# A change to a kernel

A Trainium2 kernel in raw Bass. Each change is traced through the code before it is run; then its result is given, and at the end why.

## The inputs

From the reference program:

~~~python
kernel_name = 'mk_conv_seq_d4_conv_nchw64_r4_9de1a8'
~~~

The reference program's inputs, by name, type and shape:

~~~text
x: float32 [8, 16, 64, 64]
L0_conv_ln_w: float32 [16]
L0_conv_ln_b: float32 [16]
L0_conv_w01: float32 [16, 1, 1, 7]
L0_conv_b01: float32 [16]
L0_conv_w11: float32 [16, 1, 1, 11]
L0_conv_b11: float32 [16]
L0_conv_w21: float32 [16, 1, 1, 21]
L0_conv_b21: float32 [16]
L0_conv_w02: float32 [16, 1, 7, 1]
L0_conv_b02: float32 [16]
L0_conv_w12: float32 [16, 1, 11, 1]
L0_conv_b12: float32 [16]
L0_conv_w22: float32 [16, 1, 21, 1]
L0_conv_b22: float32 [16]
L0_conv_proj_w: float32 [16, 16]
L0_conv_proj_b: float32 [16]
L1_conv_gauss_kernel: float32 [9, 9]
L1_conv_w1: float32 [16, 32]
L1_conv_b1: float32 [32]
L1_conv_w2: float32 [32, 1]
L1_conv_b2: float32 [1]
L2_conv_shift1: float32 [1, 16, 1, 1]
L2_conv_shift2: float32 [1, 16, 1, 1]
L2_conv_weight: float32 [16, 16, 3, 3]
L2_conv_w1: float32 [1, 16, 1, 1]
L2_conv_gamma: float32 [16]
L2_conv_beta: float32 [16]
L2_conv_running_mean: float32 [16]
L2_conv_running_var: float32 [16]
L3_conv_gauss_kernel: float32 [9, 9]
L3_conv_w1: float32 [16, 32]
L3_conv_b1: float32 [32]
L3_conv_w2: float32 [32, 1]
L3_conv_b2: float32 [1]
~~~

## The kernel

This version passes the check below. Parts that the changes do not touch are left out, as marked.

~~~python
from contextlib import ExitStack
import numpy as np
import concourse.bass as bass
from concourse import mybir
F32 = mybir.dt.float32
F32R = mybir.dt.float32r
ALU = mybir.AluOpType
ACT = mybir.ActivationFunctionType
P = 128
B, C, H, W = 8, 16, 64, 64
HEADS = 8
CP = C // HEADS
PIX = H * W
BANK = 512
ROWS = BANK // W
CHUNKS = PIX // BANK
PXT = PIX // P
KW = (21, 11, 7)
CENTRE = KW[0] // 2
BAND = H + W - 1
KG = 9
R = KG // 2
BLK = 8
PADDED = H + 2 * R
CB = W // BLK
# ... lines 26 to 31 left out
LN_EPS = 1e-5
L2_EPS_SQ = 1e-24
NORM_EPS = 1e-5
VECS = ["ln_w", "ln_b", "proj_b", "shift1", "shift2", "gamma", "beta", "mean", "var", "w1",
        "g1_b1", "g1_b2", "g3_b1", "g3_b2"]
VEC = {name: i for i, name in enumerate(VECS)}
def spread(ap, shape):
    return ap.broadcast_to(list(shape))
def build(nc, d, band, out):
    keep = ExitStack()
    with keep:
        def sb(stack, name, shape):
            return stack.enter_context(nc.sbuf_tensor(name, shape, F32))
        def sem(name):
            return keep.enter_context(nc.semaphore(name))
        ident = sb(keep, "ident", [P, P])
        vec = sb(keep, "vec", [P, len(VECS)])
        pad_a = sb(keep, "pad_a", [P, PADDED, PADDED])
        ps = keep.enter_context(nc.psum_tensor("ps", [P, 8, BANK], F32))
# ... lines 51 to 56 left out
        with ExitStack() as l0:
            x0 = sb(l0, "x0", [P, PIX])
            xrow = sb(l0, "xrow", [P, HEADS, B, H])
            xcol = sb(l0, "xcol", [P, HEADS, B, W])
            toep = sb(l0, "toep", [P, 2, C, P])
            pair = sb(l0, "pair", [P, P])
            rn = sb(l0, "rn", [P, HEADS * 16])
            beta = sb(l0, "beta_o", [P, 2, HEADS])
            projblk = sb(l0, "projblk", [P, P])
            const_in = sem("const_in")
            x_again = sem("x_again")
            with ExitStack() as ln:
                l0_norm(nc, sem, lambda n, s: sb(ln, n, s), d, ident, vec, pad_a, ps, x0,
                        xrow, xcol, toep, pair, beta, projblk, const_in, later, band, x_again)
            o1c = sb(l0, "o1c", [P, HEADS, B, W])
            o2r = sb(l0, "o2r", [P, HEADS, B, H])
            with ExitStack() as cv:
                l0_conv(nc, sem, lambda n, s: sb(cv, n, s), ident, pair, ps, xrow, xcol, toep, projblk,
                        beta, o1c, o2r, rn)
            attn_c = sb(l0, "attn_c", [P, B, HEADS, W])
            attn_r = sb(l0, "attn_r", [P, B, HEADS, H])
# ... lines 78 to 85 stand in the diff
        norm = sb(keep, "norm", [P, 2])
        wb = keep.enter_context(nc.sbuf_tensor("wb", [P, TAPS, P], F32R))
        with ExitStack() as g:
            negative = sb(g, "negative", [P, TAPS * P])
            raw, raw_in = later["c_weight"]
            wb_ready = sem("wb_ready")
            blur(nc, sem, lambda n, s: sb(g, "g1_" + n, s), "g1", later, ident, vec, ps, pad_a, norm, pad_b, None,
                 beside=lambda dve: binary_weights(dve, raw, negative, wb, raw_in, wb_ready))
        with ExitStack() as c:
            binconv(nc, sem, lambda n, s: sb(c, n, s),
                    lambda n, s: c.enter_context(nc.sbuf_tensor(n, s, F32R)), vec, ps, wb, norm, pad_a, pad_b)
        with ExitStack() as g:
            blur(nc, sem, lambda n, s: sb(g, "g3_" + n, s), "g3", later, ident, vec, ps, pad_b, norm, None, out)
def turned_view(lay):
    return lay[:].rearrange("p n b h -> p (n b h)").rearrange("p (m i) -> p m i", i=32)
# ... lines 101 to 120 stand in the diff
    xc_copied = sem("xc_copied")
    squared = sem("squared")
    bias_mm = sem("bias_mm")
    bias_read = sem("bias_read")
    zeroed = sem("zeroed")
    taps_in = sem("taps_in")
    taps_summed = sem("taps_summed")
    band_out = sem("band_out")
# ... lines 129 to 147 stand in the diff
            xv = d["x"].rearrange("b (n cp) h w -> cp b n (h w)", cp=CP)
            sp.dma_start(centre[:], d["centre"]).then_inc(centre_in, 16)
            for j in range(4):
                cols = slice(j * PIX // 4, (j + 1) * PIX // 4)
                for cp in range(CP):
                    sp.dma_start(x0[64 * cp:64 * cp + 64, cols],
                                 xv[cp].rearrange("b n f -> (b n) f")[:, cols]).then_inc(x_in[j], 16)
            sp.wait_ge(taps_summed, 2)
            sp.dma_start(band, taps[:, 0, :]).then_inc(band_out, 16)
            sp.wait_ge(band_out, 16)
            for t in range(2):
                for k in range(2):
                    src = bass.AP(tensor=band.tensor, offset=t * C * BAND, ap=[[1, W], [BAND, C], [1, W]])
                    part = slice(64 * k, 64 * k + 64) if t == 0 else slice(k, P, 2)
                    sp.dma_start(windows[part, t], src).then_inc(windows_in, 16)
            for name, (t, arrived) in later.items():
                sp.dma_start(t[:], d[name]).then_inc(arrived, 16)
            sp.wait_ge(centred, CHUNKS)
            sp.dma_start(x0[:], d["x"].rearrange("b c h w -> (b c) (h w)")).then_inc(x_again, 16)
        @block.gpsimd
        def _(pool):
            pool.memset(pad_a[:], 0.0).then_inc(zeroed, 1)
            pool.wait_ge(windows_in, 16 * 4)
            pool.wait_ge(const_in, 16 * CONSTS)
            pool.tensor_tensor(toep[:, 0].rearrange("p c (k w) -> p c k w", k=2),
                               spread(windows[:, 0, :, ::-1].unsqueeze(2), [P, C, 2, W]),
                               spread(mask[:, 0].unsqueeze(1).unsqueeze(3), [P, C, 2, W]), ALU.mult)\
                .then_inc(toep_ready, 1)
            pool.tensor_tensor(toep[:, 1].rearrange("p c (h k) -> p c h k", k=2),
                               spread(windows[:, 1, :, ::-1].unsqueeze(3), [P, C, H, 2]),
                               spread(mask[:, 1].unsqueeze(1).unsqueeze(1), [P, C, H, 2]), ALU.mult)\
                .then_inc(toep_ready, 1)
        @block.tensor
        def _(pe):
            pe.wait_ge(centre_in, 16)
            for j in range(CHUNKS):
                if j % 2 == 0:
# ... lines 185 to 226 stand in the diff
        def turned_out(lay, g):
# ... lines 228 to 266 stand in the diff
                    dve.wait_ge(taps_summed, 1)
                dve.tensor_tensor(taps[:, 0], taps[:, 0], taps[:, k], ALU.add).then_inc(taps_summed, 1)
            for j in range(CHUNKS):
                dve.wait_ge(centred, j + 1)
                dve.tensor_copy(xc[:, j * BANK:(j + 1) * BANK], ps[:, j, :]).then_inc(xc_copied, 1)
# ... lines 272 to 299 stand in the diff
    ssum = sb("ssum", [P, 4, HEADS, B])
    nsq = sb("nsq", [P, HEADS, 4, HALF])
    root = sb("root", [P, HEADS * 16])
    lay = (xrow, xcol)
    def channels(t, n):
        return turned_view(lay[t]).rearrange("p (c b n) i -> p n c b i", c=CP, b=B)[:, n]
    conv_mm = sem("conv_mm")
    conv_v = sem("conv_v")
    conv_s = sem("conv_s")
    turn_mm = sem("turn_mm")
    turn_v = sem("turn_v")
    turn_s = sem("turn_s")
    proj_mm = sem("proj_mm")
    proj_out = sem("proj_out")
    squared = sem("q_squared")
    summed = sem("summed")
    nsq_mm = sem("nsq_mm")
    nsq_ready = sem("nsq_ready")
    norm_ready = sem("norm_ready")
    rn_ready = sem("rn_ready")
    JOBS = 2 * CHUNKS
    TENSORS = ((xrow, 2, 0, 0), (o1c, 1, 0, 1), (xcol, 0, 1, 0), (o2r, 3, 1, 1))
# ... lines 322 to 326 left out
    with nc.Block() as block:
        @block.tensor
        def _(pe):
            for j in range(JOBS):
                t, n = divmod(j, HEADS)
                if j >= 4:
                    wait_evacuated(pe, j - 4, conv_v, conv_s)
                for cp in range(CP):
                    mm = pe.matmul(ps[:, j % 4, 256 * cp:256 * cp + 256], toep[:, t, CP * n + cp, :],
                                   channels(t, n)[:, cp], start=True, stop=True)
                mm.then_inc(conv_mm, 1)
            for j in range(JOBS):
                t, g = divmod(j, CHUNKS)
                if g == 0:
                    wait_evacuated(pe, (t + 1) * HEADS - 1, conv_v, conv_s)
# ... lines 342 to 345 left out
                for i in range(4):
                    mm = pe.transpose(ps[:, j % 4, P * i:P * i + P], turned_view(lay[t])[:, :, 4 * g + i], ident[:])
                mm.then_inc(turn_mm, 1)
            for i, (_, _, t, inner) in enumerate(TENSORS):
                planes = img[t][:] if inner == 0 else img[t][:].rearrange("p h w -> p w h")
                for g in range(CHUNKS):
                    j = CHUNKS * i + g
# ... lines 353 to 358 left out
                    for hh in range(ROWS):
                        for cp in range(CP):
                            mm = pe.matmul(ps[64 * cp:64 * cp + 64, j % 4, 64 * hh:64 * hh + 64],
                                           planes[:, ROWS * g + hh], projblk[:, 64 * cp:64 * cp + 64],
                                           start=True, stop=True)
                    mm.then_inc(proj_mm, 1)
            pe.wait_ge(summed, 4 * HEADS)
            pe.matmul(ps[:, NORM_BANK, 0:4 * HEADS * B], pair[:], ssum[:].rearrange("p t m b -> p (t m b)"),
                      start=True, stop=True).then_inc(nsq_mm, 1)
        def evacuate(eng, copy, odd, on_conv, on_turn):
            for j in range(odd, JOBS, 2):
                t, n = divmod(j, HEADS)
                eng.wait_ge(conv_mm, j + 1)
                copy(channels(t, n), ps[:, j % 4, :].rearrange("p (c b i) -> p c b i", c=CP, b=B))\
                    .then_inc(on_conv, 1)
            for j in range(odd, JOBS, 2):
                t, g = divmod(j, CHUNKS)
                eng.wait_ge(turn_mm, j + 1)
                if t == 0:
                    copy(img[t][:, ROWS * g:ROWS * g + ROWS, :].rearrange("p r c -> p (r c)"),
                         ps[:, j % 4, :]).then_inc(on_turn, 1)
                else:
                    copy(img[t][:].rearrange("p (k i) h -> p i k h", k=2)[:, 4 * g:4 * g + 4],
                         ps[:, j % 4, :].rearrange("p (i h k) -> p i k h", i=4, k=2)).then_inc(on_turn, 1)
        @block.scalar
        def _(act):
            evacuate(act, act.copy, 1, conv_s, turn_s)
            for i in range(len(TENSORS)):
                act.wait_ge(proj_out, CHUNKS * (i + 1))
                for m in range(HEADS):
                    if HEADS * i + m >= 4:
                        act.wait_ge(summed, HEADS * i + m - 3)
                    act.activation(sqs[:, m % 4, :], TENSORS[i][0][:, m].rearrange("p b h -> p (b h)"),
                                   ACT.Square).then_inc(squared, 1)
            act.wait_ge(nsq_ready, CP)
            act.activation(root[:], nsq[:].rearrange("p m t k -> p (m t k)"), ACT.Sqrt).then_inc(norm_ready, 1)
        @block.vector
        def _(dve):
            evacuate(dve, dve.tensor_copy, 0, conv_v, turn_v)
            def row_sums(i, m):
                dve.wait_ge(squared, HEADS * i + m + 1)
                dve.tensor_reduce(ssum[:, TENSORS[i][1], m, :], sqs[:, m % 4, :].rearrange("p (b h) -> p b h", b=B),
                                  mybir.AxisListType.X, ALU.add).then_inc(summed, 1)
            for i, (dst, _, t, _) in enumerate(TENSORS):
                for g in range(CHUNKS):
                    dve.wait_ge(proj_mm, CHUNKS * i + g + 1)
                    dve.tensor_tensor(dst[:, :, :, ROWS * g:ROWS * g + ROWS].rearrange("p m b h -> p h m b"),
                                      ps[:, g % 4, :].rearrange("p (h b m) -> p h m b", h=ROWS, b=B),
                                      spread(beta[:, t, :].unsqueeze(1).unsqueeze(3), [P, ROWS, HEADS, B]),
                                      ALU.add).then_inc(proj_out, 1)
                    if i > 0:
                        row_sums(i - 1, g)
            for m in range(HEADS):
                row_sums(3, m)
            dve.wait_ge(nsq_mm, 1)
            for odd in range(2):
                part = slice(64 * odd, 64 * odd + 64)
                sums = ps[part, NORM_BANK, 0:4 * HEADS * B].rearrange("p (t m k o) -> p o m t k", t=4, m=HEADS, o=2)
                dve.tensor_scalar(nsq[part], sums[:, odd], L2_EPS_SQ, None, ALU.max).then_inc(nsq_ready, 1)
            dve.wait_ge(norm_ready, 1)
            dve.reciprocal(rn[:], root[:]).then_inc(rn_ready, 1)
def l0_attention(nc, sem, sb, ident, ps, o1r, o1c, o2c, o2r, rn, attn_c, attn_r, after):
    q1 = [sb(f"q1{s}", [P, B, H]) for s in range(2)]
    q2 = [sb(f"q2{s}", [P, B, W]) for s in range(2)]
    k1 = sb("k1", [P, B, H])
    k2 = sb("k2", [P, B, W])
# ... lines 425 to 427 left out
    V = H + 1
# ... lines 429 to 441 left out
    QUAD = [(64 * cp, 64 * cp + 64) for cp in range(CP)]
    NORM, SCORE, OUT = (0, 1), (2, 3), ((4, 5), (6, 7))
# ... lines 444 to 448 left out
    def head(lay, m):
        return lay[:, bass.ds(m, 1)].rearrange("p o b h -> p (o b h)")
    def flat(t):
        return t[:].rearrange("p b h -> p (b h)")
    def spread_norms(pe, m, s, pair):
        if pair == 0:
            pe.wait_ge(rn_head, m + 1)
        for t in (2 * pair, 2 * pair + 1):
            if not (is0(m) and pair == 0):
                pe.wait_ge(unit, 4 * m + t - 1)
            for k in range(4):
                tr = pe.transpose(ps[:, NORM[t % 2], P * k:P * k + P],
                                  spread(rnh[s][:, 4 * t + k:4 * t + k + 1], [P, P]), ident[:])
            tr.then_inc(rn_spread, 1)
    def scores(pe, m, s):
        for t, (q, k) in enumerate(((q1[s], k1), (q2[s], k2))):
            pe.wait_ge(unit, 4 * m + 2 * t + 2)
            for b in range(B):
                for lo, hi in QUAD:
                    mm = pe.matmul(ps[lo:hi, SCORE[t], 64 * b:64 * b + 64], k[:, b, :], q[:, b, :],
                                   start=True, stop=True)
            mm.then_inc(score_mm, 1)
    def outputs(pe, m, s, t):
# ... lines 472 to 475 left out
        for first in range(2):
            for b0 in range(B // 2):
                for i, (b, bank) in enumerate(((b0, OUT[t][0]), (b0 + 4, OUT[t][1]))):
                    lo, hi = QUAD[first ^ i]
                    mm = pe.matmul(ps[lo:hi, bank, V * b0:V * b0 + V], e[t][lo:hi, b, :],
                                   v[s][t][lo:hi, b, :], start=True, stop=True)
        mm.then_inc(av_mm, 1)
# ... lines 483 to 488 left out
    def values(act, m, s):
        for t, src in enumerate((o1c, o2r)):
            if not (isinstance(m, int) and m < 2):
                act.wait_ge(av_mm, 2 * (m - 2) + t + 1)
            act.copy(v[s][t][:, :, 0:H], head(src, m).rearrange("p (b h) -> p b h", b=B)).then_inc(v_head, 1)
# ... lines 494 to 499 left out
    def normalise(dve, m, s, pair):
        dst = ((q1[s], k1), (q2[s], k2))[pair]
        src = ((o2r, o1r), (o1c, o2c))[pair]
        if not (isinstance(m, int) and m < 2):
            dve.wait_ge(attn_out, 2 * (m - 2) + 2)
        for i in range(2):
            t = 2 * pair + i
            dve.wait_ge(rn_spread, 4 * m + t + 1)
            dve.tensor_tensor(flat(dst[i]), head(src[i], m), ps[:, NORM[i], :], ALU.mult).then_inc(unit, 1)
    def finish(dve, m, s, t):
# ... lines 510 to 513 left out
        dve.reciprocal(rz[t][:].rearrange("p (k b) -> p k b", k=2), sums[:, :, :, H]).then_inc(rz_ready, 1)
# ... lines 515 to 517 left out
        dve.tensor_tensor(mean[t][:].rearrange("p (k b) h -> p k b h", k=2), sums[:, :, :, 0:H],
                          spread(rz[t][:].rearrange("p (k b) -> p k b", k=2).unsqueeze(3), [P, 2, HALF, H]),
# ... lines 520 to 522 left out
        dve.tensor_tensor(dst, mean[t][:], (q2, q1)[t][s][:], ALU.add).then_inc(attn_out, 1)
# ... lines 524 to 535 left out
    def heads_of(eng, head_steps):
# ... lines 537 to 541 left out
        for m in range(HEADS - 2, HEADS):
            head_steps(eng, m, m % 2, m + 1 < HEADS)
    def wait_attention(eng, t):
        eng.wait_ge(unit, 4 * HEADS)
        eng.wait_ge(attn_out, 2 * HEADS - 1 + t)
# ... lines 547 to 572 left out
            heads_of(pool, pool_head)
def l0_out(sem, sb, vec, ps, x0, x_again, attn_c, attn_r, out_weights, pad, turned):
    bias2 = sb("bias2", [P, 1])
    cols_turned = sem("o_cols_turned")
    rows_turned = sem("o_rows_turned")
    projected = sem("o_projected")
    added = sem("o_added")
    bias2_ready = sem("o_bias2")
    outblk, outblk_in = out_weights
    turned_c, turned_r = turned
    columns = attn_c[:].rearrange("p (q b) n w -> p q w (b n)", q=2)
    rows = attn_r[:].rearrange("p (q b) n h -> p q h (b n)", q=2)
    HALF_H, HALF_W, STRIP = H // 2, W // 2, 16
    def corner(g):
        strip, right = divmod(g, 2)
        return STRIP * strip, HALF_W * right, strip // 2, right
    def on_tensor(pe, wait_attention):
        def project(g):
            top, left, low, right = corner(g)
# ... lines 592 to 598 stand in the diff
                               turned_r[:, q, top:top + STRIP, :], start=False, stop=True)
            mm.then_inc(projected, 1)
        pe.wait_ge(outblk_in, 16)
        pe.wait_ge(cols_turned, 2 * 4)
        for g in range(CHUNKS):
            if g % 2 == 0:
                pe.wait_ge(rows_turned, 2 * (g // 2) + 2)
            project(g)
    def on_scalar(act, wait_attention):
        wait_attention(act, 0)
    def on_vector(dve, wait_attention):
        pb = vec[:, VEC["proj_b"]:VEC["proj_b"] + 1]
        dve.tensor_tensor(bias2[:], pb, pb, ALU.add).then_inc(bias2_ready, 1)
        dve.wait_ge(bias2_ready, 1)
        wait_attention(dve, 1)
# ... lines 614 to 620 stand in the diff
            dve.scalar_tensor_tensor(
                out=pad[:, R + top:R + top + STRIP, R + left:R + left + HALF_W],
                in0=ps[:, g, :].rearrange("p (h w) -> p h w", w=HALF_W), scalar=bias2[:, 0:1],
                in1=x0[:].rearrange("p (h w) -> p h w", w=W)[:, top:top + STRIP, left:left + HALF_W],
                op0=ALU.add, op1=ALU.add).then_inc(added, 1)
        dve.wait_ge(x_again, 16)
        for j in range(4):
            for q in range(2):
                part = slice(STRIP * j, STRIP * j + STRIP)
                dve.transpose(turned_r[:, q, part], rows[:, q, part]).then_inc(rows_turned, 1)
            if j > 0:
                add(2 * j - 2)
                add(2 * j - 1)
        add(CHUNKS - 2)
        add(CHUNKS - 1)
    return on_tensor, on_scalar, on_vector
def blur(nc, sem_, sb, tag, later, ident, vec, ps, pad, norm, to_clear, out, beside=None):
    def sem(name):
        return sem_(f"{tag}_{name}")
# ... lines 640 to 644 left out
    xt = [sb(f"xt{s}", [P, CB, B, 2 * C]) for s in range(2)]
# ... lines 646 to 650 left out
    num = [sb(f"num{s}", [P, BANK]) for s in range(2)]
    rz = sb("rzb", [P, 4, HALF])
    mix = sb("mix", [P, 4, B, C])
    stats = sb("stats", [P, RB, 6])
    mv = sb("mv", [P, 2])
    std = sb("stdb", [P, 2])
    shift = sb("shift", [P, 1])
    result = sb("result", [P, PIX]) if out is not None else None
# ... lines 659 to 680 left out
    rooted = sem("rooted")
    finished = [sem(f"finished{k}") for k in range(2)]
    stored = sem("stored")
    O_BANK, NT_BANK, XT_BANK, MLP_BANK = 4, 5, 6, 7
    def is0(r):
        return isinstance(r, int) and r == 0
    def pe_hidden(pe, r, i):
# ... lines 688 to 693 left out
        rows = bass.ds(BLK * r + R, BLK)
        pe.matmul(ps[:, MLP_BANK, :], w1[:, i, :], pad[:, rows, R:R + W],
                  start=True, stop=True).then_inc(hid_mm, 1)
    def pe_ks(pe, r):
        pe.wait_ge(hid_out, 2 * r + 2)
        for i in range(2):
            for k in range(4):
                px = hid[i][:, 2 * k:2 * k + 2].rearrange("p t r c -> p (t r c)")
                mm = pe.matmul(ps[32 * k:32 * k + 32, MLP_BANK, 0:P], w2[:, i, :], px,
                               start=(i == 0), stop=(i == 1))
        mm.then_inc(ks_mm, 1)
    def pe_ks_turn(pe, r):
        pe.wait_ge(small, 4 * r + 1)
        pe.transpose(ps[:, MLP_BANK, P:2 * P], relu[:], ident[:]).then_inc(ks_turned, 1)
    def pe_xt(pe, g, s, k):
        bank = (XT_BANK, MLP_BANK)[k]
# ... lines 710 to 715 left out
        for j in range(4):
            cb = 4 * k + j
            tr = pe.transpose(ps[:, bank, P * j:P * j + P],
                              tile[s][:, cb].rearrange("p r c -> p (r c)"), ident[:])
        tr.then_inc(xt_mm, 1)
    def pe_spread(pe, r, s, u):
# ... lines 722 to 725 left out
        for k in range(4):
            tr = pe.transpose(ps[:, u % 4, P * k:P * k + P], spread(scl[s][:, k, u:u + 1], [P, P]),
                              ident[:])
        tr.then_inc(scl_spread, 1)
    def pe_blur(pe, r, s, i, part):
        if part == 0:
# ... lines 732 to 735 left out
        for cb in range(4 * part, 4 * part + 4):
            for t in range(2):
                for j in range(HALF):
                    b = HALF * i + j
                    mm = pe.matmul(ps[32 * j:32 * j + 32, O_BANK, 64 * cb:64 * cb + 64],
                                   xt[(s + t) % 2][:, cb, b, :], wgt[s][b][:, t, cb, :],
                                   start=(t == 0), stop=(t == 1))
        if part == 1:
            mm.then_inc(blurred, 1)
    def pe_turn(pe, r, i):
# ... lines 746 to 750 left out
        for k in range(4):
            tr = pe.transpose(ps[:, NT_BANK, P * k:P * k + P], num[i][:, P * k:P * k + P], ident[:])
        tr.then_inc(num_turned, 1)
    def pe_low(pe, r):
        pe.wait_ge(mixed, 2 * r + 2)
        for k in range(4):
            px = mix[:, k].rearrange("p b c -> p (b c)")
            tr = pe.transpose(ps[:, NT_BANK, P * k:P * k + P], px, ident[:])
        tr.then_inc(low_mm, 1)
    def pe_row(pe, r, s, do):
        for u in range(B):
# ... lines 762 to 766 left out
            if u < 2 and do.first:
                pe_hidden(pe, 1, u)
            if u == (2 if do.first else 0) and do.next:
# ... lines 770 to 773 left out
            if u == (3 if do.first else 2) and do.next:
# ... lines 775 to 794 left out
    def act_hidden(act, r, i):
# ... lines 796 to 798 left out
        act.activation(hid[i][:].rearrange("p k r c -> p r k c"),
                       ps[:, MLP_BANK, :].rearrange("p (r k c) -> p r k c", r=BLK, k=CB), ACT.Relu,
                       bias=vec[:, VEC[tag + "_b1"]:VEC[tag + "_b1"] + 1], scale=1.0).then_inc(hid_out, 1)
    def act_xt(act, g, s, k):
# ... lines 803 to 805 left out
        act.copy(xt[s][:, 4 * k:4 * k + 4, :, 0:C],
# ... lines 807 to 811 left out
    def act_num(act, r, i):
# ... lines 813 to 815 left out
        act.copy(num[i][:], ps[:, O_BANK, :]).then_inc(num_out, 1)
# ... lines 817 to 834 left out
    def dve_small(dve, r, s, k):
        flat = scl[s][:].rearrange("p k b -> p (k b)")
        if k == 0:
# ... lines 838 to 840 left out
            dve.tensor_scalar(relu[:], ps[:, MLP_BANK, 0:P], vec[:, VEC[tag + "_b2"]:VEC[tag + "_b2"] + 1],
                              0.0, ALU.add, ALU.max).then_inc(small, 1)
            return
        dve.wait_ge(small, 4 * r + k)
        if k == 1:
            dve.wait_ge(ks_turned, r + 1)
            ks = ps[:, MLP_BANK, P:2 * P].rearrange("p (k m) -> p k m", k=4)[:, :, 0:B]
            dve.tensor_scalar(sm[0][:].rearrange("p (k b) -> p k b", k=4), ks, 20.0, 1.0, ALU.mult, ALU.add).then_inc(small, 1)
        if k == 2:
            dve.tensor_tensor(sm[1][:], sm[0][:], sm[0][:], ALU.mult).then_inc(small, 1)
        if k == 3:
            dve.reciprocal(flat, sm[1][:]).then_inc(small, 1)
# ... lines 853 to 860 left out
    def dve_mix(dve, r, i):
        nt = ps[:, NT_BANK, :].rearrange("p (k b m) -> p k b m", k=4, b=HALF)
        dve.wait_ge(num_turned, 2 * r + i + 1)
        dve.reciprocal(rz[:], nt[:, :, :, C]).then_inc(rz_ready, 1)
# ... lines 865 to 867 left out
        dve.tensor_tensor(mix[:, :, HALF * i:HALF * i + HALF, :], nt[:, :, :, 0:C],
                          spread(rz[:].unsqueeze(3), [P, 4, HALF, C]), ALU.mult).then_inc(mixed, 1)
    def dve_enhance(dve, r):
        dve.wait_ge(low_mm, r + 1)
        rows = pad[:, bass.ds(BLK * r + R, BLK), R:R + W].rearrange("p r (k c) -> p r k c", c=BLK)
        low = ps[:, NT_BANK, :].rearrange("p (k r c) -> p r k c", k=CB, r=BLK)
        dve.tensor_tensor(rows, rows, low, ALU.add).then_inc(enhanced, 1)
    def dve_stats(dve, r):
        dve.wait_ge(enhanced, r + 1)
        dve.bn_stats(stats[:, bass.ds(r, 1), :].rearrange("p o s -> p (o s)"),
                     pad[:, bass.ds(BLK * r + R, BLK), R:R + W]).then_inc(stat, 1)
# ... lines 879 to 909 left out
    with nc.Block() as block:
# ... lines 911 to 919 left out
        def _(pool):
# ... lines 921 to 929 left out
            for s in range(2):
                pool.memset(xt[s][:, :, :, C:2 * C], 0.0).then_inc(const_ready, 1)
            pool.wait_ge(const_ready, 2)
            for s in range(2):
                pool.memset(xt[s][:, :, :, C:C + 1], 1.0).then_inc(const_ready, 1)
# ... lines 935 to 956 left out
        def _(act):
# ... lines 958 to 963 left out
            act.activation(std[:, 1:2], std[:, 0:1], ACT.Sqrt).then_inc(rooted, 1)
            if out is not None:
                act.wait_ge(tail, 5)
                for j in range(1, 4, 2):
                    rows, dst = quarter(j)
                    act.activation(dst, rows, ACT.Identity, bias=shift[:, 0:1], scale=norm[:, 1:2])\
                        .then_inc(finished[1], 1)
        @block.vector
        def _(dve):
            for a in arrived:
                dve.wait_ge(a, 16)
            dve.scalar_tensor_tensor(out=gband[:].rearrange("p t m -> p (t m)"),
                                     in0=gband_in[:].rearrange("p t m -> p (t m)"), scalar=-4.5,
                                     in1=gmask[:].rearrange("p t m -> p (t m)"),
                                     op0=ALU.mult, op1=ALU.add).then_inc(band_ready, 1)
# ... lines 979 to 987 left out
            dve.tensor_scalar(std[:, 0:1], mv[:, 1:2], NORM_EPS, None, ALU.add).then_inc(tail, 1)
            dve.wait_ge(rooted, 1)
            dve.reciprocal(norm[:, 1:2], std[:, 1:2]).then_inc(tail, 1)
            dve.tensor_copy(norm[:, 0:1], mv[:, 0:1]).then_inc(tail, 1)
            if out is not None:
# ... lines 993 to 995 left out
                for j in range(0, 4, 2):
                    rows, dst = quarter(j)
                    dve.tensor_scalar(dst, rows, norm[:, 0:1], norm[:, 1:2], ALU.subtract, ALU.mult)\
# ... lines 999 to 1005 left out
def binconv(nc, sem_, sb, sbr, vec, ps, wb, norm, pad, pad_to):
    def sem(name):
        return sem_("c_" + name)
# ... lines 1009 to 1015 left out
    shift_map = sb("shift_map", [P, ROWS + 2, W])
    bn = sb("bn", [P, 4])
    resid = [sb(f"resid{s}", [P, ROWS, W]) for s in range(2)]
    lin = [sb(f"lin{s}", [P, ROWS, W]) for s in range(2)]
    bn_step = sem("bn_step")
    rooted = sem("rooted")
    normed = sem("normed")
# ... lines 1023 to 1030 left out
    col = lambda name: vec[:, VEC[name]:VEC[name] + 1]
    TAP_BANK = 7
    def piece_rows(g):
        return (0 if g == 0 else ROWS * g + 2), ROWS * g + ROWS + 2
    def piece(t, g, off=0):
        first, last = piece_rows(g)
        return t[:, off + first:off + last, off:off + HALO]
    def fresh(g):
        first, last = max(0, piece_rows(g)[0] - 1), min(H, piece_rows(g)[1] - 1)
        return pad[:, R + first:R + last, R:R + W]
    def chunk(t, g):
        return t[:, R + ROWS * g:R + ROWS * g + ROWS, R:R + W]
    with nc.Block() as block:
        @block.tensor
        def _(pe):
            for g in range(CHUNKS):
# ... lines 1047 to 1050 left out
                for t in range(TAPS):
                    dh, dw = t // 3, t % 3
                    for part in (high, rest):
                        mm = pe.matmul(ps[:, g % 4, :], wb[:, t, :],
                                       part[:, ROWS * g + dh:ROWS * g + dh + ROWS, dw:dw + W],
                                       start=(k == 0), stop=(k == 2 * TAPS - 1))
                        k += 1
                mm.then_inc(conv_mm, 1)
                if g == 0:
                    for t in range(TAPS):
                        mm = pe.matmul(ps[:, TAP_BANK, 2 * t:2 * t + 2], wb[:, t, :].bitcast(F32),
                                       vec[:, VEC["shift1"]:VEC["shift1"] + 2], start=True, stop=True)
                    mm.then_inc(tap_mm, 1)
        @block.scalar
        def _(act):
            for g in range(CHUNKS):
                act.wait_ge(normed, g + 1)
                act.copy(piece(high, g), piece(pad, g, R - 1)).then_inc(rounded, 1)
                if g == 1:
                    act.wait_ge(bn_step, 1)
                    act.activation(bn[:, 3:4], bn[:, 2:3], ACT.Sqrt).then_inc(rooted, 1)
        @block.vector
        def _(dve):
            def normalise(g):
                dve.tensor_scalar(fresh(g), fresh(g), norm[:, 0:1], norm[:, 1:2], ALU.subtract, ALU.mult)\
                    .then_inc(normed, 1)
            def rest_of(g):
                dve.wait_ge(rounded, g + 1)
                dve.tensor_tensor(piece(rest, g), piece(pad, g, R - 1), piece(high, g).bitcast(F32),
                                  ALU.subtract).then_inc(split, 1)
            dve.tensor_scalar(bn[:, 2:3], col("var"), NORM_EPS, None, ALU.add).then_inc(bn_step, 1)
# ... lines 1082 to 1086 left out
            dve.wait_ge(rooted, 1)
            dve.reciprocal(bn[:, 1:2], bn[:, 3:4]).then_inc(bn_step, 1)
# ... lines 1089 to 1092 left out
            dve.scalar_tensor_tensor(out=bn[:, 1:2], in0=col("w1"), scalar=1.0, in1=bn[:, 0:1],
                                     op0=ALU.add, op1=ALU.mult).then_inc(bn_step, 1)
# ... lines 1095 to 1100 left out
            dve.scalar_tensor_tensor(out=tapk[:].rearrange("p r c -> p (r c)"), in0=taps[:, 1],
                                     scalar=col("w1"), in1=tap1[:], op0=ALU.mult, op1=ALU.add)\
                .then_inc(map_step, 1)
            step = 2
            for src, dst in ((lambda i: tapk[:, :, i], lambda i: colk[:, :, i]),
                             (lambda i: colk[:, i, :], lambda i: edge[:, i, :])):
                dve.wait_ge(map_step, step)
                dve.tensor_tensor(dst(0), src(1), src(2), ALU.add).then_inc(map_step, 1)
                dve.tensor_tensor(dst(2), src(0), src(1), ALU.add).then_inc(map_step, 1)
                dve.wait_ge(map_step, step + 2)
                dve.tensor_tensor(dst(1), dst(2), src(2), ALU.add).then_inc(map_step, 1)
# ... lines 1112 to 1115 left out
            dve.tensor_scalar(ef, ef, bn[:, 0:1], bn[:, 2:3], ALU.mult, ALU.add).then_inc(map_step, 1)
            dve.wait_ge(map_step, step + 1)
            first = step + 1
            for rows, cls in ((slice(0, 1), 0), (slice(1, ROWS + 1), 1), (slice(ROWS + 1, ROWS + 2), 2)):
                n = rows.stop - rows.start
                for cols, ccls in ((slice(0, 1), 0), (slice(1, W - 1), 1), (slice(W - 1, W), 2)):
                    dve.tensor_copy(shift_map[:, rows, cols],
                                    spread(edge[:, cls:cls + 1, ccls:ccls + 1], [P, n, cols.stop - cols.start]))\
                        .then_inc(map_step, 1)
            for g in range(CHUNKS):
                if g + 3 < CHUNKS:
                    normalise(g + 3)
                if g + 2 < CHUNKS:
                    rest_of(g + 2)
                if g == 0:
                    dve.wait_ge(map_step, first + 9)
                if g >= 2:
                    dve.wait_ge(lin_ready, g - 1)
                at = 0 if g == 0 else 2 if g == CHUNKS - 1 else 1
                dve.tensor_tensor(resid[g % 2][:], chunk(pad, g), shift_map[:, at:at + ROWS], ALU.add)\
                    .then_inc(resid_ready, 1)
                dve.wait_ge(resid_ready, g + 1)
                dve.wait_ge(conv_mm, g + 1)
                if g >= 2:
                    dve.wait_ge(clipped, g - 1)
                dve.scalar_tensor_tensor(out=lin[g % 2][:].rearrange("p r w -> p (r w)"), in0=ps[:, g % 4, :],
                                         scalar=bn[:, 1:2], in1=resid[g % 2][:].rearrange("p r w -> p (r w)"),
                                         op0=ALU.mult, op1=ALU.add).then_inc(lin_ready, 1)
                dve.wait_ge(lin_ready, g + 1)
                dve.tensor_scalar(chunk(pad_to, g), lin[g % 2][:], 1.0, -1.0, ALU.min, ALU.max)\
                    .then_inc(clipped, 1)
def shape_constants():
    ident = np.eye(P, dtype=np.float32)
# ... lines 1149 to 1155 stand in the diff
    v = (qj[:, None, None] - pc[None, None, :]) + 0 * u
    inside = (u >= 0) & (u < KG) & (v >= 0) & (v < KG)
    gmask = np.where(inside, 0.0, OFF_BAND).astype(np.float32)
# ... lines 1159 to 1165 stand in the diff
    part = np.arange(P)
    plane_cp, plane_b, plane_n = part // 64, (part // HEADS) % B, part % HEADS
    chan = CP * plane_n + plane_cp
    own_b, own_c = np.divmod(part, C)
    f = {k: np.asarray(x) for k, x in i.items()}
    a["x"] = f["x"]
    vec = np.zeros((P, len(VECS)), np.float32)
    for name, src in (("ln_w", "L0_conv_ln_w"), ("ln_b", "L0_conv_ln_b"), ("proj_b", "L0_conv_proj_b"),
                      ("shift1", "L2_conv_shift1"), ("shift2", "L2_conv_shift2"),
                      ("gamma", "L2_conv_gamma"), ("beta", "L2_conv_beta"),
                      ("mean", "L2_conv_running_mean"), ("var", "L2_conv_running_var"),
                      ("w1", "L2_conv_w1")):
        vec[:, VEC[name]] = f[src].reshape(C)[chan if name.startswith("ln") else own_c]
    for tag, lay in (("g1", "L1_conv_"), ("g3", "L3_conv_")):
        vec[:, VEC[tag + "_b1"]] = f[lay + "b1"][part % HIDDEN]
        vec[:, VEC[tag + "_b2"]] = f[lay + "b2"][0]
        w1 = np.zeros((P, 2, HALF, HIDDEN), np.float32)
        w1[part, own_b // HALF, own_b % HALF] = f[lay + "w1"][own_c]
        a[tag + "_w1"] = w1.reshape(P, 2, P)
        w2 = np.zeros((P, 2, 32), np.float32)
        for i in range(2):
            w2[part, i, HALF * i + part // HIDDEN] = f[lay + "w2"][part % HIDDEN, 0]
        a[tag + "_w2"] = w2
        g = np.zeros((P, 2, BLK * BLK), np.float32)
        g[inside] = f[lay + "gauss_kernel"][u[inside], v[inside]]
        a[tag + "_gband"] = g
    a["vec"] = vec
    taps = np.zeros((2, len(KW), C, BAND), np.float32)
    for t in range(2):
        for k, width in enumerate(KW):
            first = W - 1 - width // 2
            taps[t, k, :, first:first + width] = f[f"L0_conv_w{2 - k}{t + 1}"].reshape(C, width)
    a["taps"] = taps.transpose(0, 2, 1, 3).reshape(2 * C, len(KW), BAND)
    one = np.ones(1, np.float32)
    a["bias_lhs"] = np.stack([np.concatenate([f["L0_conv_b" + k + str(t)] for k in "210"] + [one])
                              for t in (1, 2)], 1)
    pw = f["L0_conv_proj_w"]
    a["bias_rhs"] = np.concatenate([pw.T] * 3 + [f["L0_conv_proj_b"][None]])
    same = plane_b[:, None] == plane_b[None, :]
    ii, oo = np.nonzero(same)
    blk = np.zeros((P, P), np.float32)
    blk[ii, oo] = pw[chan[oo], chan[ii]]
    a["projblk"] = blk
    outblk = np.zeros((CP, 2, 32, 2, HALF, C), np.float32)
    for cp in range(CP):
        for k in range(2):
            for q in range(32):
                outblk[cp, k, q, k, q // HEADS] = pw[:, CP * (q % HEADS) + cp]
    a["outblk"] = outblk.reshape(P, 2, 64)
    ii, oo = np.nonzero(own_b[:, None] == own_b[None, :])
    wt = f["L2_conv_weight"].reshape(C, C, 9)
    cw = np.zeros((P, 9, P), np.float32)
    cw[ii, :, oo] = wt[own_c[oo], own_c[ii]]
    a["c_weight"] = cw.reshape(P, 9 * P)
    return {k: np.ascontiguousarray(x) for k, x in a.items()}
def kernel(**inputs):
# ... lines 1222 to 1226 left out
    out = nc.dram_tensor("out", (B, C, H, W), F32, kind="ExternalOutput").ap()
    band = nc.dram_tensor("band", (2 * C, BAND), F32, kind="Internal").ap()
# ... lines 1229 to 1231 left out
~~~

## The check

Each version is built for the chip and then run in the instruction-level simulator with its race detector on. The run must end, and the outputs must be finite and agree with the reference within bounds. A version can fail by a data race, a semaphore race, a deadlock, NaN or inf, wrong values, a read of memory that it has not written, or a refusal by the build. The simulator fills memory that was never written with NaN and refuses most reads of bytes that still belong to an earlier tile.

## Change 1, to the kernel above

~~~diff
--- before.py
+++ after.py
@@ -78,8 +78,8 @@
             with ExitStack() as hd:
                 after = l0_out(sem, lambda n, s: sb(hd, n, s), vec, ps, x0, x_again, attn_c, attn_r,
                                later["outblk"], pad_a,
-                               [t[:].rearrange("p n b h -> p (n b h)").rearrange("p (q a l) -> p q a l", q=2, l=32)
-                                for t in (xrow, xcol)])
+                               [t[:].rearrange("p n b h -> p (n b h)").rearrange("p (q a l) -> p q a l", q=2, l=l)
+                                for t, l in ((xrow, W), (xcol, W // 2))])
                 l0_attention(nc, sem, lambda n, s: sb(hd, n, s), ident, ps,
                              xrow, o1c, xcol, o2r, rn, attn_c, attn_r, after)
         pad_b = sb(keep, "pad_b", [P, PADDED, PADDED])
@@ -101,20 +101,20 @@
 def l0_norm(nc, sem, sb, d, ident, vec, pad_a, ps, x0, xrow, xcol, toep, pair, beta,
             projblk, const_in, later, band, x_again):
     centre = sb("centre", [P, P])
-    meansel = sb("meansel", [P, 32])
-    var_row = sb("var_row", [P, 2 * BANK])
+    meansel = sb("meansel", [P, 4, 32])
+    planesel = sb("planesel", [P, 4, P])
+    eps = sb("eps", [P, 1])
     taps = sb("taps", [2 * C, len(KW), BAND])
     windows = sb("windows", [P, 2, C, W])
     mask = sb("mask", [P, 2, 2])
     nb = len(KW) * C + 1
+    PIECE = PIX // 16
     bias_lhs = sb("bias_lhs", [nb, 2])
     bias_rhs = sb("bias_rhs", [nb, C])
     xc = sb("xc", [P, PIX])
     sq = sb("sq", [P, PIX])
-    var = sb("var", [P, PXT * B])
-    std = sb("std", [P, PXT * B])
-    rstd = sb("rstd", [P, PXT, B])
-    wide = sb("wide", [P, PXT, CP, B, HEADS])
+    std = sb("std", [P, PIECE])
+    rstd = sb("rstd", [P, PIECE])
     x_in = [sem(f"x_in{j}") for j in range(4)]
     centre_in = sem("centre_in")
     centred = sem("centred")
@@ -129,19 +129,21 @@
     windows_in = sem("windows_in")
     toep_ready = sem("toep_ready")
     var_mm = sem("var_mm")
-    var_out = [sem(f"var_out{a}") for a in range(2)]
-    var_turned = sem("var_turned")
-    eps_added = sem("eps_added")
+    eps_set = sem("eps_set")
     rooted = sem("rooted")
     rstd_ready = sem("rstd_ready")
-    rstd_wide = [sem(f"rstd_wide{cp}") for cp in range(CP)]
     rstd_spread = sem("rstd_spread")
     scaled = sem("scaled")
     normed = sem("normed")
     turned = sem("turned")
     evac_v = sem("evac_v")
     evac_s = sem("evac_s")
-    CONSTS = 8
+    CONSTS = 6
+    meansel_in = sem("meansel_in")
+    planesel_in = sem("planesel_in")
+    ident_in = sem("ident_in")
+    VAR_BANK, BIAS_BANK = 7, 6
+    ORDER = (0, 2, 4, 6, 1, 3, 5, 7)
     with nc.Block() as block:
         @block.sync
         def _(sp):
@@ -185,42 +187,45 @@
                     pe.wait_ge(x_in[j // 2], 32)
                 pe.matmul(ps[:, j, :], centre[:], x0[:, j * BANK:(j + 1) * BANK],
                           start=True, stop=True).then_inc(centred, 1)
+            def average(q):
+                for c in range(4):
+                    piece = 4 * q + c
+                    if c % 2 == 0:
+                        pe.wait_ge(squared, piece // 2 + 1)
+                    mm = pe.matmul(ps[32 * q:32 * q + 32, VAR_BANK, 0:PIECE], meansel[:, c, :],
+                                   sq[:, PIECE * piece:PIECE * piece + PIECE], start=(c == 0), stop=(c == 3))
+                if q == 3:
+                    mm.then_inc(var_mm, 1)
+            pe.wait_ge(meansel_in, 16)
+            pe.wait_ge(xc_copied, 8)
+            for q in range(3):
+                average(q)
             pe.wait_ge(const_in, 16 * CONSTS)
-            pe.wait_ge(xc_copied, 5)
             for t in range(2):
-                mm = pe.matmul(ps[:, 4, C * t:C * t + C], spread(bias_lhs[:, t:t + 1], [nb, P]),
+                mm = pe.matmul(ps[:, BIAS_BANK, C * t:C * t + C], spread(bias_lhs[:, t:t + 1], [nb, P]),
                                bias_rhs[:], start=True, stop=True)
             mm.then_inc(bias_mm, 1)
-            for a in range(2):
-                pe.wait_ge(xc_copied, 6 + a)
-                for q in range(4):
-                    pe.wait_ge(squared, 4 * a + q + 1)
-                    mm = pe.matmul(ps[32 * q:32 * q + 32, 5 + a, :], meansel[:],
-                                   sq[:, BANK * (4 * a + q):BANK * (4 * a + q + 1)], start=True, stop=True)
-                mm.then_inc(var_mm, 1)
-            for a in range(2):
-                pe.wait_ge(xc_copied, 1 + a)
-                pe.wait_ge(var_out[a], 1)
+            average(3)
+            pe.wait_ge(planesel_in, 16)
+            pe.wait_ge(bias_read, 4)
+            for h in range(2):
+                pe.wait_ge(rstd_ready, h + 1)
                 for c in range(4):
-                    tr = pe.transpose(ps[:, a, P * c:P * c + P], var_row[:, BANK * a + P * c:BANK * a + P * c + P],
-                                      ident[:])
-                tr.then_inc(var_turned, 1)
-            pe.wait_ge(bias_read, 4)
-            for t in range(PXT):
-                if t % 4 == 0:
-                    for cp in range(CP):
-                        pe.wait_ge(rstd_wide[cp], t // 4 + 1)
-                tr = pe.transpose(ps[:, t // 4, P * (t % 4):P * (t % 4) + P],
-                                  wide[:, t].rearrange("p c b n -> p (c b n)"), ident[:])
-                if t % 4 == 3:
-                    tr.then_inc(rstd_spread, 1)
+                    for q in range(4):
+                        rows = slice(32 * q, 32 * q + 32)
+                        at = slice(h * PIECE // 2, (h + 1) * PIECE // 2)
+                        mm = pe.matmul(ps[:, 2 * q + c // 2, :].rearrange("p (s f) -> p s f", s=2)[:, c % 2, at],
+                                       planesel[rows, c, :], rstd[rows, at], start=True, stop=True)
+                    if h == 1 and c % 2 == 1:
+                        mm.then_inc(rstd_spread, 1)
+            pe.wait_ge(ident_in, 16)
             for base, lines in ((0, sq[:].rearrange("p (i m) -> p i m", m=P)),
                                 (CHUNKS, sq[:].rearrange("p (m i) -> p i m", m=P))):
-                for g in range(CHUNKS):
+                for k, g in enumerate(ORDER):
                     if base == 0:
-                        pe.wait_ge(normed, g + 1)
+                        pe.wait_ge(normed, k + 1)
                     else:
-                        pe.wait_ge(evac_s if g % 2 else evac_v, g // 2 + 1)
+                        pe.wait_ge(evac_s if k % 2 else evac_v, k // 2 + 1)
                     for i in range(4):
                         tr = pe.transpose(ps[:, g, P * i:P * i + P], lines[:, 4 * g + i], ident[:])
                     tr.then_inc(turned, 1)
@@ -228,39 +233,37 @@
             return turned_view(lay)[:, :, 4 * g:4 * g + 4].rearrange("p m i -> p i m")
         def turned_in(g):
             return ps[:, g, :].rearrange("p (i m) -> p i m", m=P)
-        def widen(copy, j, cp):
-            tiles = slice(4 * j, 4 * j + 4)
-            copy(wide[:, tiles, cp], spread(rstd[:, tiles, :].unsqueeze(3), [P, 4, B, HEADS]))\
-                .then_inc(rstd_wide[cp], 1)
         @block.scalar
         def _(act):
             act.dma_start(taps[:], d["taps"]).then_inc(taps_in, 16)
-            for t, name in ((meansel, "meansel"), (ident, "ident"), (vec, "vec"), (bias_lhs, "bias_lhs"),
+            act.dma_start(meansel[:], d["meansel"]).then_inc(meansel_in, 16)
+            act.dma_start(planesel[:], d["planesel"]).then_inc(planesel_in, 16)
+            act.dma_start(ident[:], d["ident"]).then_inc(ident_in, 16)
+            for t, name in ((vec, "vec"), (bias_lhs, "bias_lhs"),
                             (bias_rhs, "bias_rhs"), (pair, "pair"), (mask, "mask"), (projblk, "projblk")):
                 act.dma_start(t[:], d[name]).then_inc(const_in, 16)
-            act.wait_ge(const_in, 16 * CONSTS)
             for j in range(CHUNKS):
                 act.wait_ge(xc_copied, j + 1)
-                act.activation(sq[:, j * BANK:(j + 1) * BANK], xc[:, j * BANK:(j + 1) * BANK],
-                               ACT.Square).then_inc(squared, 1)
-            act.wait_ge(var_mm, 2)
-            act.copy(var_row[:, BANK:2 * BANK], ps[:, 6, :]).then_inc(var_out[1], 1)
-            act.wait_ge(eps_added, 2)
-            act.activation(std[:], var[:], ACT.Sqrt).then_inc(rooted, 1)
-            act.wait_ge(rstd_ready, 1)
-            for j in range(CHUNKS):
-                widen(act.copy, j, 1)
-            for j in range(CHUNKS):
-                act.wait_ge(scaled, j + 1)
+                act.activation(sq[:, j * BANK:(j + 1) * BANK], xc[:, j * BANK:(j + 1) * BANK], ACT.Square)\
+                    .then_inc(squared, 1)
+            act.wait_ge(eps_set, 1)
+            act.wait_ge(var_mm, 1)
+            for h in range(2):
+                part = slice(h * PIECE // 2, (h + 1) * PIECE // 2)
+                act.activation(std[:, part], ps[:, VAR_BANK, part], ACT.Sqrt, bias=eps[:, 0:1], scale=1.0).then_inc(rooted, 1)
+            act.wait_ge(const_in, 16 * CONSTS)
+            for k, j in enumerate(ORDER):
+                act.wait_ge(scaled, k + 1)
                 act.activation(sq[:, j * BANK:(j + 1) * BANK], xc[:, j * BANK:(j + 1) * BANK],
                                ACT.Identity, bias=vec[:, VEC["ln_b"]:VEC["ln_b"] + 1],
                                scale=vec[:, VEC["ln_w"]:VEC["ln_w"] + 1]).then_inc(normed, 1)
             for lay, base in ((xrow, 0), (xcol, CHUNKS)):
-                for g in range(1, CHUNKS, 2):
-                    act.wait_ge(turned, base + g + 1)
-                    act.copy(turned_out(lay, g), turned_in(g)).then_inc(evac_s, 1)
+                for k in range(1, CHUNKS, 2):
+                    act.wait_ge(turned, base + k + 1)
+                    act.copy(turned_out(lay, ORDER[k]), turned_in(ORDER[k])).then_inc(evac_s, 1)
         @block.vector
         def _(dve):
+            dve.memset(eps[:], LN_EPS).then_inc(eps_set, 1)
             dve.wait_ge(taps_in, 16)
             for k in (1, 2):
                 if k == 2:
@@ -272,28 +275,20 @@
             dve.wait_ge(bias_mm, 1)
             for t in range(2):
                 for cp in range(CP):
-                    src = ps[64 * cp:64 * cp + 64, 4, C * t:C * t + C].rearrange("p (n c) -> p c n", c=CP)
+                    src = ps[64 * cp:64 * cp + 64, BIAS_BANK, C * t:C * t + C].rearrange("p (n c) -> p c n", c=CP)
                     dve.tensor_copy(beta[64 * cp:64 * cp + 64, t, :], src[:, cp, :]).then_inc(bias_read, 1)
-            dve.wait_ge(var_mm, 1)
-            dve.tensor_copy(var_row[:, 0:BANK], ps[:, 5, :]).then_inc(var_out[0], 1)
-            for a in range(2):
-                dve.wait_ge(var_turned, a + 1)
-                tiles = ps[:, a, :].rearrange("p (c q m) -> p q c m", c=4, q=4)[:, :, :, 0:B]
-                dve.tensor_scalar(var[:].rearrange("p (a q c b) -> p a q c b", a=2, q=4, c=4)[:, a], tiles,
-                                  LN_EPS, None, ALU.add).then_inc(eps_added, 1)
-            dve.wait_ge(rooted, 1)
-            dve.reciprocal(rstd[:].rearrange("p t b -> p (t b)"), std[:]).then_inc(rstd_ready, 1)
-            dve.wait_ge(rstd_ready, 1)
-            for j in range(CHUNKS):
-                widen(dve.tensor_copy, j, 0)
-            for j in range(CHUNKS):
-                dve.wait_ge(rstd_spread, j + 1)
+            for h in range(2):
+                part = slice(h * PIECE // 2, (h + 1) * PIECE // 2)
+                dve.wait_ge(rooted, h + 1)
+                dve.reciprocal(rstd[:, part], std[:, part]).then_inc(rstd_ready, 1)
+            for k, j in enumerate(ORDER):
+                dve.wait_ge(rstd_spread, k // 4 + 1)
                 dve.tensor_tensor(xc[:, j * BANK:(j + 1) * BANK], xc[:, j * BANK:(j + 1) * BANK],
                                   ps[:, j, :], ALU.mult).then_inc(scaled, 1)
             for lay, base in ((xrow, 0), (xcol, CHUNKS)):
-                for g in range(0, CHUNKS, 2):
-                    dve.wait_ge(turned, base + g + 1)
-                    dve.tensor_copy(turned_out(lay, g), turned_in(g)).then_inc(evac_v, 1)
+                for k in range(0, CHUNKS, 2):
+                    dve.wait_ge(turned, base + k + 1)
+                    dve.tensor_copy(turned_out(lay, ORDER[k]), turned_in(ORDER[k])).then_inc(evac_v, 1)
 def l0_conv(nc, sem, sb, ident, pair, ps, xrow, xcol, toep, projblk, beta, o1c, o2r, rn):
     img = [sb(f"conv_img{t}", [P, H, W]) for t in range(2)]
     sqs = sb("sqs", [P, 4, BANK])
@@ -592,7 +587,7 @@
             first = top - HALF_H * low
             for q in range(2):
                 pe.matmul(ps[64 * q:64 * q + 64, g, :], outblk[:, low, :],
-                          turned_c[:, q, left:left + HALF_W, first:first + STRIP].rearrange("p w h -> p h w"),
+                          turned_c[:, q, first:first + STRIP, left:left + HALF_W],
                           start=True, stop=False)
             for q in range(2):
                 mm = pe.matmul(ps[64 * q:64 * q + 64, g, :], outblk[:, right, :],
@@ -614,7 +609,8 @@
         for j in range(4):
             for q in range(2):
                 part = slice(STRIP * j, STRIP * j + STRIP)
-                dve.transpose(turned_c[:, q, part], columns[:, q, part]).then_inc(cols_turned, 1)
+                dve.transpose(turned_c[:, q, :, part].rearrange("p h w -> p w h"), columns[:, q, part])\
+                    .then_inc(cols_turned, 1)
         def add(g):
             top, left, low, right = corner(g)
             dve.wait_ge(projected, g + 1)
@@ -1149,7 +1145,9 @@
     plane_b = (np.arange(P) // HEADS) % B
     same = plane_b[:, None] == plane_b[None, :]
     centre = (ident - same / C).astype(np.float32)
-    meansel = ((plane_b[:, None] == np.arange(32)) / C).astype(np.float32)
+    row_c, row_b = np.divmod(np.arange(32), B)
+    meansel = ((plane_b[:, None, None] == row_b) & (row_c == np.arange(4)[:, None])).astype(np.float32) / C
+    planesel = np.tile((meansel.transpose(2, 1, 0) > 0).astype(np.float32), (4, 1, 1))
     qi, qj = np.divmod(np.arange(P), QC)
     pr, pc = np.divmod(np.arange(BLK * BLK), BLK)
     u = qi[:, None, None] + BLK * np.arange(2)[None, :, None] - pr[None, None, :]
@@ -1159,7 +1157,7 @@
     bits = np.stack([np.arange(P) // 64, np.arange(P) % 2], 1)
     mask = (bits[:, :, None] == np.arange(2)).astype(np.float32)
     pair = np.tile(np.eye(64, dtype=np.float32), (CP, CP))
-    return {"ident": ident, "centre": centre, "meansel": meansel,
+    return {"ident": ident, "centre": centre, "meansel": meansel, "planesel": planesel,
             "pair": pair, "mask": mask, "gmask": gmask}, (u, v, inside)
 def lay_out(i):
     a, (u, v, inside) = shape_constants()
~~~

### Trace

1. Hunks in order.
- `build`: `turned` views become xrow with l=64 and xcol with l=32.
- `l0_norm` buffers: `meansel` [P,4,32], `planesel` [P,4,P], `eps` [P,1], `std` and `rstd` [P,256]. `var_row`, `var` and `wide` go.
- Semaphores: `eps_set`, `meansel_in`, `planesel_in`, `ident_in` come. `var_out`, `var_turned`, `eps_added`, `rstd_wide` go. CONSTS is 6, VAR_BANK 7, BIAS_BANK 6, ORDER even banks first.
- PE: `average(q)`, bias matmuls in bank 6, spread matmuls with K=32, transposes in ORDER.
- ACT: split loads, Sqrt straight from bank 7 in two halves, normalise and evacuate in ORDER.
- DVE: memset of `eps`, two reciprocals, multiply in ORDER.
- `l0_out`: turned_c is stored h by w; its transpose writes a strided view.
- Constants: `meansel` is reshaped, `planesel` is new.

2. Turned views. xrow has 8*8*64 = 4096 elements. With q=2 and l=64, a=32, so turned_c is [P,2,32,64] as q,h,w. xcol gives [P,2,64,32]. The transpose writes `turned_c[:, q, :, part]` viewed as [P,16,32]; its input `columns[:, q, part]` is [P,16,32]. j=0 covers w 0 to 15, j=3 covers 48 to 63. The reader takes `first:first + STRIP, left:left + HALF_W`, 16 by 32 = 512 elements in h,w order, as the old rearrangement did. For g=7, top=48, low=1, first=16, left=32: in range. `pe.wait_ge(cols_turned, 2 * 4)` covers all eight writes.

3. Are the constant loads waited for? vec, bias_lhs, bias_rhs, pair, mask and projblk make 6, which matches CONSTS. PE waits on `meansel_in` before average, `planesel_in` before spread, `ident_in` before the transposes. ACT waits on const_in before using vec; the pool waits for 96 before mask. Each new semaphore receives one DMA and is waited for at 16.

4. Variance. `meansel[p,c,m]` is 1/16 where plane_b[p] equals m%8 and m//8 equals c. So row 32q+8c+b holds batch b of piece 4q+c. q=0,c=0: columns 0..255, squared >= 1. q=0,c=2: piece 2, squared >= 2. q=3,c=2: piece 14, squared >= 8. Odd c lies in the chunk already waited for. The accumulation has start at c=0 only; each q has its own quadrant of bank 7, and the Trainium skill's PSUM page states that the clear is per bank and quadrant, so groups do not disturb one another. `pe.wait_ge(xc_copied, 8)` frees banks 6 and 7 from centring.

5. Spread. `planesel[32q+m, c, p]` is 1 where m//8==c and the batches agree. The output goes to bank 2q+c//2, half c%2. Piece 4q+c starts at column 256*(4q+c), in bank (4q+c)//2: the same place. Row tile q writes only banks 2q and 2q+1, so two row tiles never share a bank. Start partitions 0, 32, 64, 96 match on both operands, and N=128. rstd_spread reaches 1 at h=1,c=1 (banks 0,2,4,6 complete) and 2 at c=3. DVE waits `k // 4 + 1` with even banks first, so it reads an even bank while PE writes odd ones. These agree.

6. Could bank 6 be overwritten under the DVE bias read? PE waits `bias_read, 4` first. That wait orders it.

7. Who still uses bank 7 when the spread starts? ACT runs, for h=0 and h=1, `act.activation(std[:, part], ps[:, VAR_BANK, part], ACT.Sqrt, ...)`. h=0 reads columns 0..127 and raises rooted to 1; h=1 reads columns 128..255 and raises it to 2. DVE takes `wait_ge(rooted, 1)`, makes the first reciprocal, and raises rstd_ready to 1. PE passes `pe.wait_ge(rstd_ready, h + 1)` with h=0 on that alone. At c=2, q=3 it writes bank 2*3+1 = 7, columns 0..127; at c=3, columns 256..383, all 128 partitions.

8. Is ACT's h=1 read ordered before those writes? PE's other waits here are `planesel_in` and `bias_read, 4`; neither depends on rooted 2. The wait for rstd_ready 2 comes only after all h=0 matmuls. So nothing orders ACT's second read of bank 7 against PE's h=0 write of bank 7. The bytes are disjoint (128..255 against 0..127 and 256..383), but bank and quadrants are the same. The Trainium skill's PSUM page says that two engines on one bank and quadrant at once collide even at disjoint columns, and asks for guarding by bank, not by address.

9. How close in time? ACT's second half is 128 elements, a few hundred ns. PE comes only after a semaphore, a DVE reciprocal and eleven matmuls. An actual overlap is unlikely, and the values would be right. Only a check of ordering by bank would object; one by bytes or actual overlap would not.

10. h=1: its writes to bank 7 columns 128..255 follow rstd_ready 2, hence rooted 2, hence ACT's read. Bytes stay safe there.

11. Other dependences. sq is rewritten by ACT after `var_mm`, so PE has finished reading it. xc is rescaled after the rstd chain, which follows all squares. `eps` is written once and ACT waits for `eps_set`. Bias AP with Sqrt is an ordinary activation operand. rstd halves are read only after their count.

12. Transposes. k=0: normed >= 1, bank 0, whose DVE read preceded scaled. k=7: bank 7, normed 8. The second pass strides all of sq, already covered by normed 8. It waits evac_v or evac_s at k//2+1, matching DVE on even k and ACT on odd k. `turned` counts base+k+1 in PE order. There is no cycle: each wait looks to earlier work.

13. Space shrinks: 16 KiB of `wide` and 4 KiB of `var_row` leave, about 2.4 KiB of selectors arrive. The DRAM binding of `planesel` in `kernel` is in left-out lines.

14. Weighing. Arithmetic, counts and layouts close. The one open place is bank 7: ACT's Sqrt for h=1 and PE's first-half spread, unordered in the same bank and all quadrants. With the check counting PSUM bank conflicts as races, a data race is the likelier forecast. A pass remains possible if the detector judges by bytes or by actual overlap.

Verdict before the run: it fails with a data race (chance of passing: 42 in 100).

### Result

The version failed with a data race.

~~~text
PsumBankConflict: PSUM bank conflict (core 0): PE WRITE(ps) and the earlier Activation READ(ps) both use PSUM bank 7, partitions 0-31, and nothing orders them: the earlier instruction is Activation instruction #20 and engine PE is only synchronized with Activation instructions through #19.
Prior Instruction I-278 : ACT Activation out=[dt.float32@std_set+128:[[256, 128], [1, 128]]] in=[dt.float32@ps_set+3712:[[4096, 128], [1, 128]], dt.float32@eps_set:[[1, 128], [1, 1]], 1, 0] func=ActivationFunctionType.Sqrt  update:S[rooted]++1
Current Instruction I-144 :  PE Matmult out=[dt.float32@ps_set+3584:[[4096, 128], [1, 128]]] in=[dt.float32@rstd_set+24576:[[256, 32], [1, 128]], dt.float32@planesel_set+49408:[[512, 32], [1, 128]]] start_tensor_calc=True stop_tensor_calc=True tile_size=(32, 128) tile_position=(96, 0) 
~~~

## Trying a fix

Steps 7 and 8 found it: `ps_set+3584` is PE's h=0, c=2, q=3 write at bank 7 column 0, `ps_set+3712` is ACT's second Sqrt half at column 128, instruction #20. PE is synchronized only through #19, the first half. A repair needs `rooted` at 2 before c=2.

~~~diff
--- before.py
+++ after.py
@@ -212,4 +212,6 @@
                 pe.wait_ge(rstd_ready, h + 1)
                 for c in range(4):
+                    if h == 0 and c == 2:
+                        pe.wait_ge(rooted, 2)
                     for q in range(4):
                         rows = slice(32 * q, 32 * q + 32)
~~~

With `rooted` at 2, both Sqrt reads of bank 7 are complete before PE's first spread write there; c=0 and c=1 touch only banks 0, 2, 4 and 6, already freed. ACT's second half needs nothing from the spread, so no cycle arises, and no count or buffer changes. The remaining risk is a later fault that this one hid, such as the strided `turned_c` transpose; by the printed code that layout agrees with its reader. Chance of passing: 88 in 100.

The patched version passed the check.

The run confirms the cure: with the wait for `rooted` at 2, bank 7 raises no message and the doubt about the strided `turned_c` transpose did not come true. The patched version was not run on a chip. At c=2 the writes to banks 1, 3 and 5 (q=0 to 2) wait too, though the fault needs it only at q=3; they are ordered after ACT's second half without need. The two-half split stays.

## Why change 1 failed

The message gives the ordering rule by bank; the PSUM page adds that two engines on one bank and quadrant collide even at disjoint columns. Before the change PE waited for both `var_out` semaphores, raised by the copies that read the variance banks, and a single Sqrt read SBUF.

By that page a chip raises an error on an overlap in time and the colliding reads mostly return wrong data; whether one would occur here was not measured.

The trace in hindsight. The forecast was right, and steps 7 and 8 decided it. Step 9 says "the values would be right"; in an overlap the PSUM page gives mostly wrong data to colliding reads. Its "Only a check of ordering by bank would object" likewise holds only without an overlap, since on one the hardware raises an error. The words "Each new semaphore receives one DMA" in step 3 hold for the three load semaphores it names; `eps_set`, also new, receives one memset increment and is waited for at 1. The doubt in step 14, whether the detector judges by bytes, is settled: it judges order by bank. Step 13 left the binding of `planesel` to lines left out; the patched version built and passed.

To carry over. When a PSUM read is split so that a later engine can start after the first part, check that every access of that engine to the same bank and quadrants is ordered after the last part that reads them, even where the columns differ.
